# A change to a kernel

A Trainium2 kernel in raw Bass. Each change is traced through the code before it is run; then its result is given, and at the end why.

## The inputs

From the reference program:

~~~python
kernel_name = 'mk_dlrm_tower_d1_rec_r8_9a1bc7'
~~~

The reference program's inputs, by name, type and shape:

~~~text
dense_ctx: float32 [1024, 16]
ids: int32 [1024, 32]
tbl_0: float32 [125000, 16]
tbl_1: float32 [12500, 16]
tbl_2: float32 [125000, 16]
tbl_3: float32 [1000, 16]
tbl_4: float32 [1250, 16]
tbl_5: float32 [1250, 16]
tbl_6: float32 [1000, 16]
tbl_7: float32 [12500, 16]
tbl_8: float32 [12500, 16]
tbl_9: float32 [125000, 16]
tbl_10: float32 [12500, 16]
tbl_11: float32 [1250, 16]
tbl_12: float32 [12500, 16]
tbl_13: float32 [12500, 16]
tbl_14: float32 [125000, 16]
tbl_15: float32 [125000, 16]
tbl_16: float32 [1250, 16]
tbl_17: float32 [1000, 16]
tbl_18: float32 [12500, 16]
tbl_19: float32 [12500, 16]
tbl_20: float32 [12500, 16]
tbl_21: float32 [125000, 16]
tbl_22: float32 [1000, 16]
tbl_23: float32 [1000, 16]
tbl_24: float32 [125000, 16]
tbl_25: float32 [125000, 16]
tbl_26: float32 [1000, 16]
tbl_27: float32 [1000, 16]
tbl_28: float32 [1000, 16]
tbl_29: float32 [125000, 16]
tbl_30: float32 [1250, 16]
tbl_31: float32 [1000, 16]
W_top1: float32 [208, 512]
b_top1: float32 [512]
W_top2: float32 [512, 256]
b_top2: float32 [256]
W_top3: float32 [256, 1]
L0_rec_W0: float32 [32, 32, 64]
L0_rec_W1: float32 [32, 64, 64]
L0_rec_W2: float32 [32, 64, 64]
~~~

## The kernel

This version passes the check below.

~~~python
from contextlib import ExitStack
import concourse.bass as bass
from concourse import mybir
F32 = mybir.dt.float32
BF16 = mybir.dt.bfloat16
I32 = mybir.dt.int32
ALU = mybir.AluOpType
ACT = mybir.ActivationFunctionType
AXX = mybir.AxisListType.X
P = 128
BATCH, FIELDS, DIM, UNITS = 1024, 32, 16, 64
QUADS = 4
PAIRS = 16
JS = BATCH // PAIRS // QUADS
GCOLS = JS * DIM
COLS = QUADS * GCOLS
HALF = COLS // 2
ROWS = HALF // DIM
SUMS = 5
SQ = 2 * SUMS
TS, SS = FIELDS // 4, UNITS // 32
RING = 4
BANKS = 4
GATHERED = 16 * JS
REPLICATED = 16 * 4
STACKED = 16 * QUADS
LOOPS = (PAIRS - 2) // 2
MLP1, MLP2 = 512, 256
def cin_tower(nc, ids, base, table, pick, w0_ab, w0, w1, w2, dense, wt1, bt1, wt2, bt2, wt3, out):
    ctx = ExitStack()
    with ctx:
        def sb(name, shape, dt=F32):
            return ctx.enter_context(nc.sbuf_tensor(name, shape, dt))
        def sem(name):
            return ctx.enter_context(nc.semaphore(name))
        ids_sb = sb("ids_sb", [P, BATCH // QUADS], I32)
        base_sb = sb("base_sb", [P, 1], I32)
        rows_sb = sb("rows_sb", [P, BATCH // QUADS], I32)
        emb = [sb(f"emb{b}", [P, GCOLS]) for b in range(2)]
        rest = sb("rest", [P, GCOLS])
        split = sb("split", [P, 3, GCOLS], BF16)
        stack = [sb(f"stack{b}", [3 * FIELDS, COLS], BF16) for b in range(2)]
        xrep = [sb(f"xrep{b}", [P, TS, COLS]) for b in range(2)]
        x_dram = nc.dram_tensor("x_scratch", (2, FIELDS, COLS), F32, kind="Internal").ap()
        pick_sb = sb("pick_sb", [3 * FIELDS, SUMS * P], BF16)
        w0_sb = sb("w0_sb", [P, SUMS, UNITS])
        w1_sb = sb("w1_sb", [P, TS, SS, UNITS])
        w2_sb = sb("w2_sb", [P, TS, SS, UNITS])
        squares = sb("squares", [P, SUMS, COLS])
        prod = [sb(f"prod{r}", [P, SS, COLS]) for r in range(RING)]
        y = [sb(f"y{n}", [P, HALF]) for n in range(3)]
        yrep1 = sb("yrep1", [P, SS, COLS])
        yrep2 = [sb(f"yrep2_{b}", [P, SS, COLS]) for b in range(2)]
        zt = sb("zt", [P, 3, PAIRS * ROWS])
        pick_f = prod[0][0:3 * FIELDS, 0, 0:SUMS * P]
        w0_a = prod[1][:, 0, 0:4 * UNITS]
        w0_b = prod[1][:, 0, 4 * UNITS:8 * UNITS]
        w0_diag = prod[1][0:FIELDS, 1, 0:UNITS]
        w0_rsum = prod[1][0:FIELDS, 1, UNITS:2 * UNITS]
        w0_csum = prod[1][0:FIELDS, 1, 2 * UNITS:3 * UNITS]
        w0_rows = prod[2][0:FIELDS, :, :].rearrange("m s n -> m (s n)")
        w0_cols = prod[3][0:FIELDS, :, :].rearrange("m s n -> m (s n)")
        wt1_sb = sb("wt1_sb", [P, 3, MLP1])
        wtd_sb = sb("wtd_sb", [DIM, MLP1])
        wt2_sb = sb("wt2_sb", [P, MLP1 // P, MLP2])
        wt3_sb = sb("wt3_sb", [P, MLP2 // P])
        bt1_sb = sb("bt1_sb", [P, MLP1 // P])
        bt2_sb = sb("bt2_sb", [P, MLP2 // P])
        dense_sb = sb("dense_sb", [DIM, 2, PAIRS * ROWS])
        h1 = xrep[0][:, 0:4, :].rearrange("p k (c n) -> p k c n", c=2)
        h2 = xrep[1][:, 0:2, :].rearrange("p k (c n) -> p k c n", c=2)
        score = yrep1[0:1, 0, :]
        acc = [ctx.enter_context(nc.psum_tensor(f"acc{n}", [P, HALF], F32)) for n in range(3)]
        sums = [ctx.enter_context(nc.psum_tensor(f"sums{n}", [P, HALF], F32)) for n in range(BANKS)]
        ids_in = sem("ids_in")
        rows_ready = sem("rows_ready")
        gathered = [sem(f"gathered{b}") for b in range(2)]
        split_step = sem("split_step")
        stack_in = [sem(f"stack_in{b}") for b in range(2)]
        x_stored = [sem(f"x_stored{b}") for b in range(2)]
        xrep_in = [[sem(f"xrep_in{b}_{t}") for t in range(TS)] for b in range(2)]
        pick_in = sem("pick_in")
        pick_ready = sem("pick_ready")
        w0_in = sem("w0_in")
        w0_step = sem("w0_step")
        w12_in = sem("w12_in")
        mlp_in = sem("mlp_in")
        sums_ready = sem("sums_ready")
        squared = sem("squared")
        layer0_done = sem("layer0_done")
        relued = [sem(f"relued{n}") for n in range(3)]
        reduced = [sem(f"reduced{n}") for n in range(3)]
        yrep1_in = sem("yrep1_in")
        yrep2_in = [sem(f"yrep2_in{b}") for b in range(2)]
        prod_ready = sem("prod_ready")
        prod_used = sem("prod_used")
        h1_done = sem("h1_done")
        h1_ready = sem("h1_ready")
        h2_done = sem("h2_done")
        h2_ready = sem("h2_ready")
        y_done = sem("y_done")
        y_ready = sem("y_ready")
        out_stored = sem("out_stored")
        def uses(half, par, ahead):
            return half + (par + ahead) // 2 + 1
        block = ctx.enter_context(nc.Block())
        @block.gpsimd
        def _(pool):
            pool.wait_ge(ids_in, 32)
            nc.gpsimd.tensor_tensor(rows_sb[:], ids_sb[:], base_sb[:].to_broadcast([P, BATCH // QUADS]),
                                    ALU.add).then_inc(rows_ready, 1)
            pool.wait_ge(rows_ready, 1)
            for p in range(PAIRS):
                par = p % 2
                if p >= 2:
                    pool.wait_ge(x_stored[par], 16 * (p // 2))
                    pool.wait_ge(split_step, 4 * (p - 1))
                for j in range(JS):
                    nc.gpsimd.indirect_dma_start(
                        emb[par][:, j * DIM:j * DIM + DIM], None, table,
                        bass.IndirectOffsetOnAxis(ap=rows_sb[:, JS * p + j:JS * p + j + 1], axis=0),
                    ).then_inc(gathered[par], 16)
                now = emb[par][:]
                pool.wait_ge(gathered[par], GATHERED * (p // 2 + 1))
                if p >= 1:
                    pool.wait_ge(stack_in[1 - par], STACKED * ((p + 1) // 2))
                nc.gpsimd.tensor_copy(split[:, 0, :], now).then_inc(split_step, 1)
                pool.wait_ge(split_step, 4 * p + 1)
                nc.gpsimd.tensor_tensor(rest[:], now, split[:, 0, :], ALU.subtract).then_inc(split_step, 1)
                pool.wait_ge(split_step, 4 * p + 2)
                nc.gpsimd.tensor_copy(split[:, 1, :], rest[:]).then_inc(split_step, 1)
                pool.wait_ge(split_step, 4 * p + 3)
                nc.gpsimd.tensor_tensor(split[:, 2, :], rest[:], split[:, 1, :], ALU.subtract).then_inc(split_step, 1)
        @block.sync
        def _(sp):
            def store_x(p, par, half):
                sp.wait_ge(gathered[par], GATHERED * (half + 1))
                sp.dma_start(x_dram[par].rearrange("m (q x) -> q m x", q=QUADS), emb[par][:]
                             ).then_inc(x_stored[par], 16)
            def load_stack(p, par, half):
                sp.wait_ge(split_step, 4 * p + 4)
                for q in range(QUADS):
                    sp.dma_start(stack[par][:, GCOLS * q:GCOLS * q + GCOLS],
                                 split[FIELDS * q:FIELDS * q + FIELDS, :, :]).then_inc(stack_in[par], 16)
            def load_xrep(p, par, half, before):
                sp.wait_ge(x_stored[par], 16 * (half + 1))
                sp.nop(nofuse=True)
                for t in range(TS):
                    if before is not None:
                        sp.wait_ge(prod_ready, before + t + 1)
                    src = x_dram[par:par + 1, 4 * t:4 * t + 4, :].to_broadcast([32, 4, COLS])
                    sp.dma_start(xrep[par][:, t, :], src).then_inc(xrep_in[par][t], 16)
            sp.dma_start(ids_sb[:], ids).then_inc(ids_in, 16)
            sp.dma_start(base_sb[:], base).then_inc(ids_in, 16)
            sp.dma_start(w0_a, w0_ab[:, 0, :]).then_inc(w0_in, 16)
            sp.dma_start(w0_b, w0_ab[:, 1, :]).then_inc(w0_in, 16)
            sp.dma_start(w0_diag, bass.AP(w0.tensor, w0.offset, [[(FIELDS + 1) * UNITS, FIELDS], [1, UNITS]])
                         ).then_inc(w0_in, 16)
            sp.dma_start(w0_rows, w0.rearrange("m h k -> m (h k)")).then_inc(w0_in, 16)
            sp.dma_start(w0_cols.rearrange("h (m k) -> h m k", k=UNITS), w0.rearrange("m h k -> h m k")
                         ).then_inc(w0_in, 16)
            store_x(0, 0, 0)
            load_stack(0, 0, 0)
            load_xrep(0, 0, 0, None)
            store_x(1, 1, 0)
            load_stack(1, 1, 0)
            load_xrep(1, 1, 0, None)
            sp.wait_ge(prod_ready, TS)
            store_x(2, 0, 1)
            load_stack(2, 0, 1)
            with sp.Fori(0, LOOPS - 1) as i:
                for par in (1, 0):
                    p = 2 * i + 2 - par
                    half = i + 1 - par
                    load_xrep(p + 1, 1 - par, half + par, 16 * p)
                    store_x(p + 2, par, half + 1)
                    load_stack(p + 2, par, half + 1)
            p = PAIRS - 3
            load_xrep(p + 1, 0, p // 2 + 1, 16 * p)
            store_x(p + 2, 1, p // 2 + 1)
            load_stack(p + 2, 1, p // 2 + 1)
            p = PAIRS - 2
            load_xrep(p + 1, 1, p // 2, 16 * p)
            sp.wait_ge(y_ready, 1)
            sp.dma_start(out, score).then_inc(out_stored, 16)
            sp.wait_ge(out_stored, 16)
        @block.scalar
        def _(act):
            def replicate(dst, src, arrived):
                pitch = src.ap[0][0]
                for s in range(SS):
                    for c in range(2):
                        act.dma_start(dst[:, s, HALF * c:HALF * c + HALF],
                                      bass.AP(src.tensor, src.offset + (UNITS * c + 32 * s) * pitch,
                                              [[pitch, 32], [0, 4], [1, HALF]])).then_inc(arrived, 16)
            def squares_of(p, par):
                if not (isinstance(p, int) and p < 1):
                    act.wait_ge(layer0_done, p)
                for i in range(SQ):
                    k, c = i // 2, i % 2
                    n = P if k < SUMS - 1 else FIELDS
                    act.wait_ge(sums_ready, SQ * p + i + 1)
                    nc.scalar.activation(squares[0:n, k, HALF * c:HALF * c + HALF],
                                         sums[(SQ * par + i) % BANKS][0:n, :], ACT.Square).then_inc(squared, 1)
            def relu0(p):
                act.wait_ge(layer0_done, p + 1)
                if not (isinstance(p, int) and p < 1):
                    act.wait_ge(reduced[0], p)
                    act.wait_ge(yrep1_in, REPLICATED * p)
                nc.scalar.activation(y[0][:], acc[0][:], ACT.Relu).then_inc(relued[0], 1)
                act.wait_ge(relued[0], p + 1)
                if not (isinstance(p, int) and p < 1):
                    act.wait_ge(prod_ready, 16 * (p - 1) if not (isinstance(p, int) and p == 1) else TS)
                replicate(yrep1, y[0][:], yrep1_in)
            def relu1(p, par, half):
                act.wait_ge(prod_used, 16 * p if not (isinstance(p, int) and p < 1) else TS)
                if not (isinstance(p, int) and p < 1):
                    act.wait_ge(reduced[1], p)
                    act.wait_ge(yrep2_in[1 - par], REPLICATED * uses(half, par, -1))
                nc.scalar.activation(y[1][:], acc[1][:], ACT.Relu).then_inc(relued[1], 1)
                act.wait_ge(relued[1], p + 1)
                if not (isinstance(p, int) and p < 2):
                    act.wait_ge(prod_ready, 16 * p - 8)
                replicate(yrep2[par], y[1][:], yrep2_in[par])
            def relu2(p, used):
                act.wait_ge(prod_used, used)
                if not (isinstance(p, int) and p < 1):
                    act.wait_ge(reduced[2], p)
                nc.scalar.activation(y[2][:], acc[2][:], ACT.Relu).then_inc(relued[2], 1)
            act.dma_start(pick_f, pick).then_inc(pick_in, 16)
            act.dma_start(w1_sb[:].rearrange("p t s k -> p (t s k)"), w1).then_inc(w12_in, 16)
            act.dma_start(w2_sb[:].rearrange("p t s k -> p (t s k)"), w2).then_inc(w12_in, 16)
            for c in range(2):
                act.dma_start(wt1_sb[UNITS * c:UNITS * c + UNITS],
                              wt1[0:3 * UNITS].rearrange("(l k) n -> k l n", k=UNITS)).then_inc(mlp_in, 16)
            act.dma_start(wtd_sb[:], wt1[3 * UNITS:3 * UNITS + DIM]).then_inc(mlp_in, 16)
            act.dma_start(wt2_sb[:], wt2.rearrange("(t p) n -> p t n", p=P)).then_inc(mlp_in, 16)
            act.dma_start(wt3_sb[:], wt3).then_inc(mlp_in, 16)
            act.dma_start(bt1_sb[:], bt1).then_inc(mlp_in, 16)
            act.dma_start(bt2_sb[:], bt2).then_inc(mlp_in, 16)
            act.dma_start(dense_sb[:].rearrange("f c n -> f (c n)"), dense).then_inc(mlp_in, 16)
            squares_of(0, 0)
            relu0(0)
            squares_of(1, 1)
            relu1(0, 0, 0)
            relu0(1)
            with act.Fori(0, LOOPS) as i:
                for par in (1, 0):
                    p = 2 * i + 2 - par
                    half = i + 1 - par
                    squares_of(p + 1, 1 - par)
                    relu1(p, par, half)
                    relu0(p + 1)
                    relu2(p - 1, 16 * p + 8)
            last = PAIRS - 1
            relu1(last, 1, last // 2)
            relu2(last - 1, 16 * last + 8)
            relu2(last, 16 * last + 16)
            act.wait_ge(mlp_in, 16 * 8)
            for m in range(MLP1 // P):
                for c in range(2):
                    act.wait_ge(h1_done, 2 * m + c + 1)
                    nc.scalar.activation(h1[:, m, c, :], (acc + sums)[(2 * m + c) % 6][:], ACT.Relu,
                                         bias=bt1_sb[:, m:m + 1]).then_inc(h1_ready, 1)
            for m in range(MLP2 // P):
                for c in range(2):
                    act.wait_ge(h2_done, 2 * m + c + 1)
                    nc.scalar.activation(h2[:, m, c, :], (acc + sums)[(2 + 2 * m + c) % 6][:], ACT.Relu,
                                         bias=bt2_sb[:, m:m + 1]).then_inc(h2_ready, 1)
            act.wait_ge(y_done, 1)
            for c in range(2):
                last_copy = nc.scalar.copy(score[:, HALF * c:HALF * c + HALF], acc[c][0:1, :])
            last_copy.then_inc(y_ready, 1)
        @block.vector
        def _(dve):
            def products(at, t, xr, yr):
                if not (isinstance(at, int) and at < RING):
                    dve.wait_ge(prod_used, at - RING + 1)
                nc.vector.tensor_tensor(prod[t % RING][:], xr[:, t:t + 1, :].to_broadcast([P, SS, COLS]), yr[:],
                                        ALU.mult).then_inc(prod_ready, 1)
            def reduce_d(n, p):
                dve.wait_ge(relued[n], p + 1)
                nc.vector.tensor_reduce(zt[:, n, bass.ds(p * ROWS, ROWS)],
                                        y[n][:].rearrange("p (r d) -> p r d", d=DIM), AXX,
                                        ALU.add).then_inc(reduced[n], 1)
            def layer1(p, par, half, at, y2=True):
                dve.wait_ge(yrep1_in, REPLICATED * (p + 1))
                for t in range(TS):
                    dve.wait_ge(xrep_in[par][t], 16 * (half + 1))
                    products(at + t, t, xrep[par], yrep1)
                    if t == 2 and y2:
                        reduce_d(2, p - 2)
            def layer2(p, par, half, at, y1, y0):
                dve.wait_ge(yrep2_in[par], REPLICATED * (half + 1))
                for t in range(TS):
                    products(at + t, t, xrep[par], yrep2[par])
                    if t == 1 and y1 is not None:
                        reduce_d(1, y1)
                    if t == 5 and y0 is not None:
                        reduce_d(0, y0)
            dve.wait_ge(pick_in, 16)
            nc.vector.tensor_copy(pick_sb[:], pick_f).then_inc(pick_ready, 1)
            dve.wait_ge(w0_in, 16 * 5)
            pairs_w = w0_sb[:, 0:4, :].rearrange("p u k -> p (u k)")
            diag_w = w0_sb[0:FIELDS, 4, :]
            nc.vector.tensor_tensor(w0_a, w0_a, w0_b, ALU.add).then_inc(w0_step, 1)
            nc.vector.tensor_reduce(w0_rsum, w0_rows.rearrange("m (h k) -> m k h", k=UNITS), AXX,
                                    ALU.add).then_inc(w0_step, 1)
            nc.vector.tensor_reduce(w0_csum, w0_cols.rearrange("h (m k) -> h k m", k=UNITS), AXX,
                                    ALU.add).then_inc(w0_step, 1)
            dve.wait_ge(w0_step, 3)
            nc.vector.tensor_scalar_mul(pairs_w, w0_a, 0.5).then_inc(w0_step, 1)
            nc.vector.tensor_tensor(w0_rsum, w0_rsum, w0_csum, ALU.add).then_inc(w0_step, 1)
            dve.wait_ge(w0_step, 5)
            nc.vector.tensor_scalar_mul(w0_sb[96:128, 3, :], w0_sb[96:128, 3, :], 0.5).then_inc(w0_step, 1)
            nc.vector.tensor_scalar_mul(w0_rsum, w0_rsum, -0.5).then_inc(w0_step, 1)
            dve.wait_ge(w0_step, 7)
            nc.vector.scalar_tensor_tensor(out=diag_w, in0=w0_diag, scalar=2.0, in1=w0_rsum, op0=ALU.mult,
                                           op1=ALU.add).then_inc(w0_step, 1)
            dve.wait_ge(w0_step, 8)
            reduce_d(0, 0)
            layer1(0, 0, 0, 0, y2=False)
            reduce_d(1, 0)
            reduce_d(0, 1)
            layer1(1, 1, 0, TS, y2=False)
            layer2(0, 0, 0, 2 * TS, 1, 2)
            layer1(2, 0, 1, 3 * TS)
            layer2(1, 1, 0, 4 * TS, 2, 3)
            with dve.Fori(1, LOOPS) as i:
                for par in (1, 0):
                    p = 2 * i + 2 - par
                    half = i + 1 - par
                    layer1(p, par, half, 16 * p - 8)
                    layer2(p - 1, 1 - par, half + par - 1, 16 * p, p, p + 1)
            last = PAIRS - 1
            layer1(last, 1, last // 2, 16 * last - 8)
            layer2(last - 1, 0, last // 2, 16 * last, last, None)
            dve.wait_ge(yrep2_in[1], REPLICATED * (last // 2 + 1))
            for t in range(TS):
                products(16 * last + 8 + t, t, xrep[1], yrep2[1])
                if t == 2:
                    reduce_d(2, last - 1)
            reduce_d(2, last)
        @block.tensor
        def _(pe):
            def pair_sums(p, par, k):
                for c in range(2):
                    i = 2 * k + c
                    if not (isinstance(p, int) and SQ * p + i < BANKS):
                        pe.wait_ge(squared, SQ * p + i - BANKS + 1)
                    n = P if k < SUMS - 1 else FIELDS
                    nc.tensor.matmul(sums[(SQ * par + i) % BANKS][0:n, :], pick_sb[:, P * k:P * k + n],
                                     stack[par][:, HALF * c:HALF * c + HALF], start=True,
                                     stop=True).then_inc(sums_ready, 1)
            def layer0(p, k):
                if k == 0 and not (isinstance(p, int) and p < 1):
                    pe.wait_ge(relued[0], p)
                pe.wait_ge(squared, SQ * p + 2 * k + 2)
                n = P if k < SUMS - 1 else FIELDS
                for c in range(2):
                    mm = nc.tensor.matmul(acc[0][UNITS * c:UNITS * c + UNITS, :], w0_sb[0:n, k, :],
                                          squares[0:n, k, HALF * c:HALF * c + HALF], start=(k == 0),
                                          stop=(k == SUMS - 1))
                if k == SUMS - 1:
                    mm.then_inc(layer0_done, 1)
            def contract(at, t, w, to):
                pe.wait_ge(prod_ready, at + t + 1)
                for s in range(SS):
                    for c in range(2):
                        mm = nc.tensor.matmul(to[UNITS * c:UNITS * c + UNITS, :], w[:, t, s, :],
                                              prod[t % RING][:, s, HALF * c:HALF * c + HALF],
                                              start=(t == 0 and s == 0), stop=(t == TS - 1 and s == SS - 1))
                    if s == SS - 1:
                        mm.then_inc(prod_used, 1)
            def layer1(p, at, par_next):
                if not (isinstance(p, int) and p < 1):
                    pe.wait_ge(relued[1], p)
                for t in range(TS):
                    contract(at, t, w1_sb, acc[1])
                    if t == 0 and par_next is not None:
                        pe.wait_ge(stack_in[par_next[0]], STACKED * par_next[1])
                    if t < SUMS and par_next is not None:
                        pair_sums(p + 1, par_next[0], t)
            def layer2(p, at, next_pair):
                if not (isinstance(p, int) and p < 1):
                    pe.wait_ge(relued[2], p)
                for t in range(TS):
                    contract(at, t, w2_sb, acc[2])
                    if next_pair is not None:
                        for k in ((0, 1), (2, 3), (4,))[t] if t < 3 else ():
                            layer0(next_pair, k)
            pe.wait_ge(pick_ready, 1)
            pe.wait_ge(stack_in[0], STACKED)
            pe.wait_ge(w0_step, 8)
            for k in range(SUMS):
                pair_sums(0, 0, k)
                if k:
                    layer0(0, k - 1)
            layer0(0, SUMS - 1)
            pe.wait_ge(w12_in, 32)
            layer1(0, 0, (1, 1))
            for k in range(SUMS):
                layer0(1, k)
            layer1(1, TS, (0, 2))
            layer2(0, 2 * TS, 2)
            layer1(2, 3 * TS, (1, 2))
            layer2(1, 4 * TS, 3)
            with pe.Fori(1, LOOPS) as i:
                for par in (1, 0):
                    p = 2 * i + 2 - par
                    half = i + 1 - par
                    layer1(p, 16 * p - 8, (1 - par, uses(half, par, 1)))
                    layer2(p - 1, 16 * p, p + 1)
            last = PAIRS - 1
            layer1(last, 16 * last - 8, None)
            layer2(last - 1, 16 * last, None)
            layer2(last, 16 * last + 8, None)
            banks = acc + sums
            pe.wait_ge(mlp_in, 16 * 8)
            pe.wait_ge(relued[2], PAIRS)
            for n in range(3):
                pe.wait_ge(reduced[n], PAIRS)
            for m in range(MLP1 // P):
                for n in range(4):
                    for c in range(2):
                        i = 2 * m + c
                        if n == 0 and i >= 6:
                            pe.wait_ge(h1_ready, i - 5)
                        lhs = wt1_sb[UNITS * c:UNITS * c + UNITS, n] if n < 3 else wtd_sb[:]
                        rhs = zt[UNITS * c:UNITS * c + UNITS, n, :] if n < 3 else dense_sb[:, c, :]
                        mm = nc.tensor.matmul(banks[i % 6][:], lhs[:, P * m:P * m + P], rhs, start=(n == 0),
                                              stop=(n == 3))
                        if n == 3:
                            mm.then_inc(h1_done, 1)
            for m in range(MLP2 // P):
                for c in range(2):
                    i = 2 * m + c
                    pe.wait_ge(h1_ready, 7 + c)
                    for k in range(MLP1 // P):
                        mm = nc.tensor.matmul(banks[(2 + i) % 6][:], wt2_sb[:, k, P * m:P * m + P], h1[:, k, c, :],
                                              start=(k == 0), stop=(k == MLP1 // P - 1))
                    mm.then_inc(h2_done, 1)
            pe.wait_ge(h2_ready, 4)
            for c in range(2):
                for k in range(MLP2 // P):
                    mm = nc.tensor.matmul(acc[c][0:1, :], wt3_sb[:, k:k + 1], h2[:, k, c, :], start=(k == 0),
                                          stop=(k == MLP2 // P - 1))
            mm.then_inc(y_done, 1)
def kernel(**inputs):
    import numpy as np
    import concourse.bacc as bacc
    from concourse.bass_utils import run_bass_kernel_spmd
    x = {k: np.asarray(v) for k, v in inputs.items()}
    tables = [x[f"tbl_{f}"] for f in range(FIELDS)]
    starts = np.cumsum([0] + [t.shape[0] for t in tables[:-1]]).astype(np.int32)
    pick = np.zeros((FIELDS, 3, SUMS, P), np.float32)
    m = np.arange(FIELDS)
    first, second = [], []
    for u in range(4):
        for i in range(4):
            h = (m + 4 * u + i + 1) % FIELDS
            pick[m, :, u, FIELDS * i + m] = 1.0
            pick[h, :, u, FIELDS * i + m] = 1.0
            first.append(m)
            second.append(h)
    pick[m, :, 4, m] = 1.0
    first, second = np.concatenate(first), np.concatenate(second)
    w0 = x["L0_rec_W0"]
    w0_ab = np.stack([w0[first, second], w0[second, first]]).reshape(2, 4, P, UNITS).transpose(2, 0, 1, 3)
    def product_weights(w):
        return w.reshape(TS, 4, SS, 32, UNITS).transpose(3, 1, 0, 2, 4).reshape(P, TS * SS * UNITS)
    arrays = {
        "ids": x["ids"].reshape(BATCH // QUADS, P).T,
        "base": np.tile(starts, QUADS).reshape(P, 1),
        "table": np.concatenate(tables, axis=0),
        "pick": pick.reshape(3 * FIELDS, SUMS * P),
        "w0_ab": w0_ab.reshape(P, 2, 4 * UNITS),
        "w0": w0,
        "w1": product_weights(x["L0_rec_W1"]),
        "w2": product_weights(x["L0_rec_W2"]),
        "dense": x["dense_ctx"].reshape(PAIRS, JS, 2, 2, DIM).transpose(4, 2, 0, 3, 1).reshape(DIM, BATCH),
        "wt1": x["W_top1"],
        "bt1": x["b_top1"].reshape(MLP1 // P, P).T,
        "wt2": x["W_top2"],
        "bt2": x["b_top2"].reshape(MLP2 // P, P).T,
        "wt3": x["W_top3"].reshape(MLP2 // P, P).T,
    }
    arrays = {k: np.ascontiguousarray(v) for k, v in arrays.items()}
    nc = bacc.Bacc("TRN2", target_bir_lowering=False, num_devices=1)
    args = [nc.dram_tensor(f"in_{k}", v.shape, mybir.dt.from_np(v.dtype), kind="ExternalInput").ap()
            for k, v in arrays.items()]
    out = nc.dram_tensor("out_score", (1, BATCH), F32, kind="ExternalOutput").ap()
    cin_tower(nc, *args, out)
    got = run_bass_kernel_spmd(nc, [{f"in_{k}": v for k, v in arrays.items()}], core_ids=[0]).results[0]["out_score"]
    return got.reshape(2, PAIRS, 2, JS).transpose(1, 3, 0, 2).reshape(BATCH, 1)
~~~

## The check

Each version is built for the chip and then run in the instruction-level simulator with its race detector on. The run must end, and the outputs must be finite and agree with the reference within bounds. A version can fail by a data race, a semaphore race, a deadlock, NaN or inf, wrong values, a read of memory that it has not written, or a refusal by the build. The simulator fills memory that was never written with NaN and refuses most reads of bytes that still belong to an earlier tile.

## Change 1, to the kernel above

~~~diff
--- before.py
+++ after.py
@@ -20,12 +20,13 @@
 SQ = 2 * SUMS
 TS, SS = FIELDS // 4, UNITS // 32
 RING = 4
-BANKS = 4
+BANKS = 2
 GATHERED = 16 * JS
 REPLICATED = 16 * 4
 STACKED = 16 * QUADS
 LOOPS = (PAIRS - 2) // 2
 MLP1, MLP2 = 512, 256
+GROUP = 2 * BATCH // PAIRS
 def cin_tower(nc, ids, base, table, pick, w0_ab, w0, w1, w2, dense, wt1, bt1, wt2, bt2, wt3, out):
     ctx = ExitStack()
     with ctx:
@@ -36,10 +37,8 @@
         ids_sb = sb("ids_sb", [P, BATCH // QUADS], I32)
         base_sb = sb("base_sb", [P, 1], I32)
         rows_sb = sb("rows_sb", [P, BATCH // QUADS], I32)
-        emb = [sb(f"emb{b}", [P, GCOLS]) for b in range(2)]
-        rest = sb("rest", [P, GCOLS])
-        split = sb("split", [P, 3, GCOLS], BF16)
-        stack = [sb(f"stack{b}", [3 * FIELDS, COLS], BF16) for b in range(2)]
+        emb = [sb(f"emb{b}", [P, 3, GCOLS]) for b in range(2)]
+        stack = [sb(f"stack{b}", [3 * FIELDS, COLS]) for b in range(2)]
         xrep = [sb(f"xrep{b}", [P, TS, COLS]) for b in range(2)]
         x_dram = nc.dram_tensor("x_scratch", (2, FIELDS, COLS), F32, kind="Internal").ap()
         pick_sb = sb("pick_sb", [3 * FIELDS, SUMS * P], BF16)
@@ -51,7 +50,7 @@
         y = [sb(f"y{n}", [P, HALF]) for n in range(3)]
         yrep1 = sb("yrep1", [P, SS, COLS])
         yrep2 = [sb(f"yrep2_{b}", [P, SS, COLS]) for b in range(2)]
-        zt = sb("zt", [P, 3, PAIRS * ROWS])
+        zt = sb("zt", [P, 3, PAIRS, ROWS])
         pick_f = prod[0][0:3 * FIELDS, 0, 0:SUMS * P]
         w0_a = prod[1][:, 0, 0:4 * UNITS]
         w0_b = prod[1][:, 0, 4 * UNITS:8 * UNITS]
@@ -60,18 +59,20 @@
         w0_csum = prod[1][0:FIELDS, 1, 2 * UNITS:3 * UNITS]
         w0_rows = prod[2][0:FIELDS, :, :].rearrange("m s n -> m (s n)")
         w0_cols = prod[3][0:FIELDS, :, :].rearrange("m s n -> m (s n)")
-        wt1_sb = sb("wt1_sb", [P, 3, MLP1])
-        wtd_sb = sb("wtd_sb", [DIM, MLP1])
+        wt1_sb = sb("wt1_sb", [P, 2, MLP1])
         wt2_sb = sb("wt2_sb", [P, MLP1 // P, MLP2])
         wt3_sb = sb("wt3_sb", [P, MLP2 // P])
         bt1_sb = sb("bt1_sb", [P, MLP1 // P])
         bt2_sb = sb("bt2_sb", [P, MLP2 // P])
-        dense_sb = sb("dense_sb", [DIM, 2, PAIRS * ROWS])
-        h1 = xrep[0][:, 0:4, :].rearrange("p k (c n) -> p k c n", c=2)
-        h2 = xrep[1][:, 0:2, :].rearrange("p k (c n) -> p k c n", c=2)
-        score = yrep1[0:1, 0, :]
+        feat = sb("feat", [P, 2, GROUP])
+        h1 = sb("h1", [P, MLP1 // P, GROUP])
+        h2 = sb("h2", [P, MLP2 // P, GROUP])
+        score = sb("score", [1, BATCH])
         acc = [ctx.enter_context(nc.psum_tensor(f"acc{n}", [P, HALF], F32)) for n in range(3)]
         sums = [ctx.enter_context(nc.psum_tensor(f"sums{n}", [P, HALF], F32)) for n in range(BANKS)]
+        h1_acc = ctx.enter_context(nc.psum_tensor("h1_acc", [P, MLP1 // P, GROUP], F32))
+        h2_acc = ctx.enter_context(nc.psum_tensor("h2_acc", [P, 4, GROUP], F32))
+        score_acc = ctx.enter_context(nc.psum_tensor("score_acc", [P, 4, GROUP], F32))
         ids_in = sem("ids_in")
         rows_ready = sem("rows_ready")
         gathered = [sem(f"gathered{b}") for b in range(2)]
@@ -94,15 +95,18 @@
         yrep2_in = [sem(f"yrep2_in{b}") for b in range(2)]
         prod_ready = sem("prod_ready")
         prod_used = sem("prod_used")
+        feat_in = sem("feat_in")
         h1_done = sem("h1_done")
         h1_ready = sem("h1_ready")
         h2_done = sem("h2_done")
         h2_ready = sem("h2_ready")
-        y_done = sem("y_done")
-        y_ready = sem("y_ready")
+        score_done = sem("score_done")
+        score_ready = sem("score_ready")
         out_stored = sem("out_stored")
         def uses(half, par, ahead):
             return half + (par + ahead) // 2 + 1
+        def upper(x):
+            return x.bitcast(BF16)[:, 1::2]
         block = ctx.enter_context(nc.Block())
         @block.gpsimd
         def _(pool):
@@ -114,34 +118,30 @@
                 par = p % 2
                 if p >= 2:
                     pool.wait_ge(x_stored[par], 16 * (p // 2))
-                    pool.wait_ge(split_step, 4 * (p - 1))
+                    pool.wait_ge(stack_in[par], STACKED * (p // 2))
                 for j in range(JS):
                     nc.gpsimd.indirect_dma_start(
-                        emb[par][:, j * DIM:j * DIM + DIM], None, table,
+                        emb[par][:, 0, j * DIM:j * DIM + DIM], None, table,
                         bass.IndirectOffsetOnAxis(ap=rows_sb[:, JS * p + j:JS * p + j + 1], axis=0),
                     ).then_inc(gathered[par], 16)
-                now = emb[par][:]
-                pool.wait_ge(gathered[par], GATHERED * (p // 2 + 1))
                 if p >= 1:
-                    pool.wait_ge(stack_in[1 - par], STACKED * ((p + 1) // 2))
-                nc.gpsimd.tensor_copy(split[:, 0, :], now).then_inc(split_step, 1)
-                pool.wait_ge(split_step, 4 * p + 1)
-                nc.gpsimd.tensor_tensor(rest[:], now, split[:, 0, :], ALU.subtract).then_inc(split_step, 1)
-                pool.wait_ge(split_step, 4 * p + 2)
-                nc.gpsimd.tensor_copy(split[:, 1, :], rest[:]).then_inc(split_step, 1)
-                pool.wait_ge(split_step, 4 * p + 3)
-                nc.gpsimd.tensor_tensor(split[:, 2, :], rest[:], split[:, 1, :], ALU.subtract).then_inc(split_step, 1)
+                    pool.wait_ge(gathered[par], GATHERED * (p // 2 + 1))
+                    for part in range(2):
+                        if part == 1:
+                            pool.wait_ge(split_step, 2 * p + 1)
+                        nc.gpsimd.tensor_tensor(emb[par][:, part + 1, :], emb[par][:, part, :],
+                                                upper(emb[par][:, part, :]), ALU.subtract).then_inc(split_step, 1)
         @block.sync
         def _(sp):
             def store_x(p, par, half):
                 sp.wait_ge(gathered[par], GATHERED * (half + 1))
-                sp.dma_start(x_dram[par].rearrange("m (q x) -> q m x", q=QUADS), emb[par][:]
+                sp.dma_start(x_dram[par].rearrange("m (q x) -> q m x", q=QUADS), emb[par][:, 0, :]
                              ).then_inc(x_stored[par], 16)
             def load_stack(p, par, half):
-                sp.wait_ge(split_step, 4 * p + 4)
+                sp.wait_ge(split_step, 2 * p + 2)
                 for q in range(QUADS):
                     sp.dma_start(stack[par][:, GCOLS * q:GCOLS * q + GCOLS],
-                                 split[FIELDS * q:FIELDS * q + FIELDS, :, :]).then_inc(stack_in[par], 16)
+                                 emb[par][FIELDS * q:FIELDS * q + FIELDS, :, :]).then_inc(stack_in[par], 16)
             def load_xrep(p, par, half, before):
                 sp.wait_ge(x_stored[par], 16 * (half + 1))
                 sp.nop(nofuse=True)
@@ -150,6 +150,25 @@
                         sp.wait_ge(prod_ready, before + t + 1)
                     src = x_dram[par:par + 1, 4 * t:4 * t + 4, :].to_broadcast([32, 4, COLS])
                     sp.dma_start(xrep[par][:, t, :], src).then_inc(xrep_in[par][t], 16)
+            def load_z01(g):
+                for n in range(2):
+                    for c in range(2):
+                        sp.dma_start(feat[UNITS * n:UNITS * n + UNITS, 0, :].rearrange(
+                            "k (p c r) -> k c p r", p=2, c=2)[:, c],
+                            zt[UNITS * c:UNITS * c + UNITS, n, bass.ds(2 * g, 2), :]).then_inc(feat_in, 16)
+            def load_z2(g):
+                for c in range(2):
+                    sp.dma_start(feat[0:UNITS, 1, :].rearrange("k (p c r) -> k c p r", p=2, c=2)[:, c],
+                                 zt[UNITS * c:UNITS * c + UNITS, 2, bass.ds(2 * g, 2), :]).then_inc(feat_in, 16)
+                sp.dma_start(feat[UNITS:UNITS + DIM, 1, :], dense[:, bass.ds(g * GROUP, GROUP)]).then_inc(feat_in, 16)
+            def load_features(g):
+                sp.wait_ge(reduced[2], 2 * g + 2)
+                sp.nop(nofuse=True)
+                if not (isinstance(g, int) and g < 1):
+                    sp.wait_ge(h1_done, g)
+                    sp.nop(nofuse=True)
+                load_z01(g)
+                load_z2(g)
             sp.dma_start(ids_sb[:], ids).then_inc(ids_in, 16)
             sp.dma_start(base_sb[:], base).then_inc(ids_in, 16)
             sp.dma_start(w0_a, w0_ab[:, 0, :]).then_inc(w0_in, 16)
@@ -168,21 +187,35 @@
             sp.wait_ge(prod_ready, TS)
             store_x(2, 0, 1)
             load_stack(2, 0, 1)
-            with sp.Fori(0, LOOPS - 1) as i:
+            for p in (1, 2):
+                load_xrep(p + 1, 1 - p % 2, (p + 1) // 2, 16 * p)
+                store_x(p + 2, p % 2, p // 2 + 1)
+                load_stack(p + 2, p % 2, p // 2 + 1)
+            with sp.Fori(1, LOOPS - 1) as i:
                 for par in (1, 0):
                     p = 2 * i + 2 - par
                     half = i + 1 - par
                     load_xrep(p + 1, 1 - par, half + par, 16 * p)
                     store_x(p + 2, par, half + 1)
                     load_stack(p + 2, par, half + 1)
+                    if par == 1:
+                        load_features(i - 1)
             p = PAIRS - 3
             load_xrep(p + 1, 0, p // 2 + 1, 16 * p)
             store_x(p + 2, 1, p // 2 + 1)
             load_stack(p + 2, 1, p // 2 + 1)
+            load_features(PAIRS // 2 - 3)
             p = PAIRS - 2
             load_xrep(p + 1, 1, p // 2, 16 * p)
-            sp.wait_ge(y_ready, 1)
-            sp.dma_start(out, score).then_inc(out_stored, 16)
+            load_features(PAIRS // 2 - 2)
+            g = PAIRS // 2 - 1
+            sp.wait_ge(reduced[1], PAIRS)
+            sp.wait_ge(h1_done, g)
+            load_z01(g)
+            sp.wait_ge(reduced[2], PAIRS)
+            load_z2(g)
+            sp.wait_ge(score_ready, PAIRS // 2)
+            sp.dma_start(out, score[:]).then_inc(out_stored, 16)
             sp.wait_ge(out_stored, 16)
         @block.scalar
         def _(act):
@@ -227,50 +260,67 @@
                 if not (isinstance(p, int) and p < 1):
                     act.wait_ge(reduced[2], p)
                 nc.scalar.activation(y[2][:], acc[2][:], ACT.Relu).then_inc(relued[2], 1)
+            def rectify_h1(g):
+                act.wait_ge(h1_done, g + 1)
+                if not (isinstance(g, int) and g < 1):
+                    act.wait_ge(h2_done, g)
+                for m in range(MLP1 // P):
+                    nc.scalar.activation(h1[:, m, :], h1_acc[:, m, :], ACT.Relu,
+                                         bias=bt1_sb[:, m:m + 1]).then_inc(h1_ready, 1)
+            def rectify_h2(g):
+                act.wait_ge(h2_done, g + 1)
+                if not (isinstance(g, int) and g < 1):
+                    act.wait_ge(score_done, g)
+                for m in range(MLP2 // P):
+                    nc.scalar.activation(h2[:, m, :], h2_acc[:, m, :], ACT.Relu,
+                                         bias=bt2_sb[:, m:m + 1]).then_inc(h2_ready, 1)
+            def keep_score(g):
+                act.wait_ge(score_done, g + 1)
+                nc.scalar.copy(score[:, bass.ds(g * GROUP, GROUP)], score_acc[0:1, 0, :]).then_inc(score_ready, 1)
             act.dma_start(pick_f, pick).then_inc(pick_in, 16)
             act.dma_start(w1_sb[:].rearrange("p t s k -> p (t s k)"), w1).then_inc(w12_in, 16)
             act.dma_start(w2_sb[:].rearrange("p t s k -> p (t s k)"), w2).then_inc(w12_in, 16)
-            for c in range(2):
-                act.dma_start(wt1_sb[UNITS * c:UNITS * c + UNITS],
-                              wt1[0:3 * UNITS].rearrange("(l k) n -> k l n", k=UNITS)).then_inc(mlp_in, 16)
-            act.dma_start(wtd_sb[:], wt1[3 * UNITS:3 * UNITS + DIM]).then_inc(mlp_in, 16)
+            act.dma_start(wt1_sb[:, 0, :], wt1[0:P]).then_inc(mlp_in, 16)
+            act.dma_start(wt1_sb[0:UNITS + DIM, 1, :], wt1[P:P + UNITS + DIM]).then_inc(mlp_in, 16)
             act.dma_start(wt2_sb[:], wt2.rearrange("(t p) n -> p t n", p=P)).then_inc(mlp_in, 16)
             act.dma_start(wt3_sb[:], wt3).then_inc(mlp_in, 16)
             act.dma_start(bt1_sb[:], bt1).then_inc(mlp_in, 16)
             act.dma_start(bt2_sb[:], bt2).then_inc(mlp_in, 16)
-            act.dma_start(dense_sb[:].rearrange("f c n -> f (c n)"), dense).then_inc(mlp_in, 16)
             squares_of(0, 0)
             relu0(0)
             squares_of(1, 1)
             relu1(0, 0, 0)
             relu0(1)
-            with act.Fori(0, LOOPS) as i:
+            for p in (1, 2):
+                squares_of(p + 1, 1 - p % 2)
+                relu1(p, p % 2, p // 2)
+                relu0(p + 1)
+                relu2(p - 1, 16 * p + 8)
+            act.wait_ge(mlp_in, 16 * 6)
+            with act.Fori(1, LOOPS) as i:
                 for par in (1, 0):
                     p = 2 * i + 2 - par
                     half = i + 1 - par
                     squares_of(p + 1, 1 - par)
+                    if par == 0:
+                        rectify_h1(i - 1)
                     relu1(p, par, half)
                     relu0(p + 1)
+                    if par == 0:
+                        rectify_h2(i - 1)
+                        keep_score(i - 1)
                     relu2(p - 1, 16 * p + 8)
             last = PAIRS - 1
+            g = PAIRS // 2 - 2
             relu1(last, 1, last // 2)
+            rectify_h1(g)
             relu2(last - 1, 16 * last + 8)
+            rectify_h2(g)
+            keep_score(g)
             relu2(last, 16 * last + 16)
-            act.wait_ge(mlp_in, 16 * 8)
-            for m in range(MLP1 // P):
-                for c in range(2):
-                    act.wait_ge(h1_done, 2 * m + c + 1)
-                    nc.scalar.activation(h1[:, m, c, :], (acc + sums)[(2 * m + c) % 6][:], ACT.Relu,
-                                         bias=bt1_sb[:, m:m + 1]).then_inc(h1_ready, 1)
-            for m in range(MLP2 // P):
-                for c in range(2):
-                    act.wait_ge(h2_done, 2 * m + c + 1)
-                    nc.scalar.activation(h2[:, m, c, :], (acc + sums)[(2 + 2 * m + c) % 6][:], ACT.Relu,
-                                         bias=bt2_sb[:, m:m + 1]).then_inc(h2_ready, 1)
-            act.wait_ge(y_done, 1)
-            for c in range(2):
-                last_copy = nc.scalar.copy(score[:, HALF * c:HALF * c + HALF], acc[c][0:1, :])
-            last_copy.then_inc(y_ready, 1)
+            rectify_h1(g + 1)
+            rectify_h2(g + 1)
+            keep_score(g + 1)
         @block.vector
         def _(dve):
             def products(at, t, xr, yr):
@@ -280,7 +330,7 @@
                                         ALU.mult).then_inc(prod_ready, 1)
             def reduce_d(n, p):
                 dve.wait_ge(relued[n], p + 1)
-                nc.vector.tensor_reduce(zt[:, n, bass.ds(p * ROWS, ROWS)],
+                nc.vector.tensor_reduce(zt[:, n, bass.ds(p, 1), :].rearrange("u o r -> u (o r)"),
                                         y[n][:].rearrange("p (r d) -> p r d", d=DIM), AXX,
                                         ALU.add).then_inc(reduced[n], 1)
             def layer1(p, par, half, at, y2=True):
@@ -318,6 +368,13 @@
             nc.vector.scalar_tensor_tensor(out=diag_w, in0=w0_diag, scalar=2.0, in1=w0_rsum, op0=ALU.mult,
                                            op1=ALU.add).then_inc(w0_step, 1)
             dve.wait_ge(w0_step, 8)
+            for part in range(2):
+                if part == 0:
+                    dve.wait_ge(gathered[0], GATHERED)
+                else:
+                    dve.wait_ge(split_step, 1)
+                nc.vector.tensor_tensor(emb[0][:, part + 1, :], emb[0][:, part, :], upper(emb[0][:, part, :]),
+                                        ALU.subtract).then_inc(split_step, 1)
             reduce_d(0, 0)
             layer1(0, 0, 0, 0, y2=False)
             reduce_d(1, 0)
@@ -350,7 +407,7 @@
                         pe.wait_ge(squared, SQ * p + i - BANKS + 1)
                     n = P if k < SUMS - 1 else FIELDS
                     nc.tensor.matmul(sums[(SQ * par + i) % BANKS][0:n, :], pick_sb[:, P * k:P * k + n],
-                                     stack[par][:, HALF * c:HALF * c + HALF], start=True,
+                                     upper(stack[par][:, HALF * c:HALF * c + HALF]), start=True,
                                      stop=True).then_inc(sums_ready, 1)
             def layer0(p, k):
                 if k == 0 and not (isinstance(p, int) and p < 1):
@@ -372,7 +429,29 @@
                                               start=(t == 0 and s == 0), stop=(t == TS - 1 and s == SS - 1))
                     if s == SS - 1:
                         mm.then_inc(prod_used, 1)
-            def layer1(p, at, par_next):
+            def hidden1(g):
+                pe.wait_ge(feat_in, 16 * 7 * (g + 1))
+                for m in range(MLP1 // P):
+                    for k, n in ((0, P), (1, UNITS + DIM)):
+                        mm = nc.tensor.matmul(h1_acc[:, m, :], wt1_sb[0:n, k, P * m:P * m + P], feat[0:n, k, :],
+                                              start=(k == 0), stop=(k == 1))
+                mm.then_inc(h1_done, 1)
+            def hidden2(g):
+                pe.wait_ge(h1_ready, MLP1 // P * (g + 1))
+                for m in range(MLP2 // P):
+                    for k in range(MLP1 // P):
+                        mm = nc.tensor.matmul(h2_acc[:, m, :], wt2_sb[:, k, P * m:P * m + P], h1[:, k, :],
+                                              start=(k == 0), stop=(k == MLP1 // P - 1))
+                mm.then_inc(h2_done, 1)
+            def scores(g):
+                pe.wait_ge(h2_ready, MLP2 // P * (g + 1))
+                if not (isinstance(g, int) and g < 1):
+                    pe.wait_ge(score_ready, g)
+                for k in range(MLP2 // P):
+                    mm = nc.tensor.matmul(score_acc[0:1, 0, :], wt3_sb[:, k:k + 1], h2[:, k, :], start=(k == 0),
+                                          stop=(k == MLP2 // P - 1))
+                mm.then_inc(score_done, 1)
+            def layer1(p, at, par_next, group=None):
                 if not (isinstance(p, int) and p < 1):
                     pe.wait_ge(relued[1], p)
                 for t in range(TS):
@@ -381,7 +460,9 @@
                         pe.wait_ge(stack_in[par_next[0]], STACKED * par_next[1])
                     if t < SUMS and par_next is not None:
                         pair_sums(p + 1, par_next[0], t)
-            def layer2(p, at, next_pair):
+                    if t == 5 and group is not None:
+                        hidden1(group)
+            def layer2(p, at, next_pair, group=None):
                 if not (isinstance(p, int) and p < 1):
                     pe.wait_ge(relued[2], p)
                 for t in range(TS):
@@ -389,6 +470,10 @@
                     if next_pair is not None:
                         for k in ((0, 1), (2, 3), (4,))[t] if t < 3 else ():
                             layer0(next_pair, k)
+                    if t == 3 and group is not None:
+                        hidden2(group)
+                    if t == 5 and group is not None:
+                        scores(group)
             pe.wait_ge(pick_ready, 1)
             pe.wait_ge(stack_in[0], STACKED)
             pe.wait_ge(w0_step, 8)
@@ -405,47 +490,21 @@
             layer2(0, 2 * TS, 2)
             layer1(2, 3 * TS, (1, 2))
             layer2(1, 4 * TS, 3)
+            pe.wait_ge(mlp_in, 16 * 6)
             with pe.Fori(1, LOOPS) as i:
                 for par in (1, 0):
                     p = 2 * i + 2 - par
                     half = i + 1 - par
-                    layer1(p, 16 * p - 8, (1 - par, uses(half, par, 1)))
-                    layer2(p - 1, 16 * p, p + 1)
+                    group = i - 1 if par == 0 else None
+                    layer1(p, 16 * p - 8, (1 - par, uses(half, par, 1)), group)
+                    layer2(p - 1, 16 * p, p + 1, group)
             last = PAIRS - 1
-            layer1(last, 16 * last - 8, None)
-            layer2(last - 1, 16 * last, None)
+            layer1(last, 16 * last - 8, None, last // 2 - 1)
+            layer2(last - 1, 16 * last, None, last // 2 - 1)
             layer2(last, 16 * last + 8, None)
-            banks = acc + sums
-            pe.wait_ge(mlp_in, 16 * 8)
-            pe.wait_ge(relued[2], PAIRS)
-            for n in range(3):
-                pe.wait_ge(reduced[n], PAIRS)
-            for m in range(MLP1 // P):
-                for n in range(4):
-                    for c in range(2):
-                        i = 2 * m + c
-                        if n == 0 and i >= 6:
-                            pe.wait_ge(h1_ready, i - 5)
-                        lhs = wt1_sb[UNITS * c:UNITS * c + UNITS, n] if n < 3 else wtd_sb[:]
-                        rhs = zt[UNITS * c:UNITS * c + UNITS, n, :] if n < 3 else dense_sb[:, c, :]
-                        mm = nc.tensor.matmul(banks[i % 6][:], lhs[:, P * m:P * m + P], rhs, start=(n == 0),
-                                              stop=(n == 3))
-                        if n == 3:
-                            mm.then_inc(h1_done, 1)
-            for m in range(MLP2 // P):
-                for c in range(2):
-                    i = 2 * m + c
-                    pe.wait_ge(h1_ready, 7 + c)
-                    for k in range(MLP1 // P):
-                        mm = nc.tensor.matmul(banks[(2 + i) % 6][:], wt2_sb[:, k, P * m:P * m + P], h1[:, k, c, :],
-                                              start=(k == 0), stop=(k == MLP1 // P - 1))
-                    mm.then_inc(h2_done, 1)
-            pe.wait_ge(h2_ready, 4)
-            for c in range(2):
-                for k in range(MLP2 // P):
-                    mm = nc.tensor.matmul(acc[c][0:1, :], wt3_sb[:, k:k + 1], h2[:, k, c, :], start=(k == 0),
-                                          stop=(k == MLP2 // P - 1))
-            mm.then_inc(y_done, 1)
+            hidden1(last // 2)
+            hidden2(last // 2)
+            scores(last // 2)
 def kernel(**inputs):
     import numpy as np
     import concourse.bacc as bacc
@@ -478,7 +537,7 @@
         "w0": w0,
         "w1": product_weights(x["L0_rec_W1"]),
         "w2": product_weights(x["L0_rec_W2"]),
-        "dense": x["dense_ctx"].reshape(PAIRS, JS, 2, 2, DIM).transpose(4, 2, 0, 3, 1).reshape(DIM, BATCH),
+        "dense": x["dense_ctx"].reshape(PAIRS, JS, QUADS, DIM).transpose(3, 0, 2, 1).reshape(DIM, BATCH),
         "wt1": x["W_top1"],
         "bt1": x["b_top1"].reshape(MLP1 // P, P).T,
         "wt2": x["W_top2"],
@@ -492,4 +551,4 @@
     out = nc.dram_tensor("out_score", (1, BATCH), F32, kind="ExternalOutput").ap()
     cin_tower(nc, *args, out)
     got = run_bass_kernel_spmd(nc, [{f"in_{k}": v for k, v in arrays.items()}], core_ids=[0]).results[0]["out_score"]
-    return got.reshape(2, PAIRS, 2, JS).transpose(1, 3, 0, 2).reshape(BATCH, 1)
+    return got.reshape(PAIRS, QUADS, JS).transpose(0, 2, 1).reshape(BATCH, 1)
~~~

### Trace

1. Hunks in order.
 - Constants: `BANKS` 4 to 2; `GROUP` = 2·1024/16 = 128.
 - Buffers: `rest` and `split` go, `emb` becomes [P,3,256] fp32, `stack` fp32, `zt` is reshaped, `wt1_sb` is [P,2,512], and `feat`, `h1`, `h2`, `score` are new.
 - PSUM: `h1_acc`, `h2_acc`, `score_acc` are added.
 - Semaphores: `feat_in`, `score_done`, `score_ready`; `split_step` now advances by 2 per pair.
 - Pool: it splits only pairs p >= 1, in place in `emb`.
 - SP: it copies features per group of two pairs. Trips p = 1, 2 are peeled.
 - Scalar: `rectify_h1`, `rectify_h2`, `keep_score` are interleaved with the pairs.
 - Vector: it splits pair 0.
 - PE: `upper(stack)` is the moving operand; `hidden1`, `hidden2`, `scores` run inside `layer1` and `layer2`.
 - Host: `dense` and the output order change.

2. Space. PSUM: 3 `acc` + 2 `sums` + three new tensors of 4·128·4 = 2048 bytes each make 8 banks exactly. In SBUF, `emb` + `stack` grow from 8704 with `rest`/`split` to 14336, the new MLP buffers add 8192, and `wt1_sb`, `wtd_sb`, `dense_sb` give back 8192. The whole is about 199200 bytes per partition against about 212992 usable, so it fits.

3. The split's arithmetic. `x.bitcast(BF16)[:, 1::2]` takes the high halfword, which is x truncated. x minus that is exact, and three truncated pieces of 8 bits cover a 24-bit significand. Rows of `stack` are 3m + part, as `pick` reshaped from (FIELDS, 3, ...) expects. The bf16 operand starts at a 2-byte multiple, which the Trainium skill's SBUF page allows. Values hold if the order holds.

4. Who increments `split_step`? Vector does it twice for pair 0, with `dve.wait_ge(split_step, 1)` between. Pool at p=1 waits only `gathered[1]` >= 256, then its part 0 increments. No Pool wait requires `split_step` >= 2 before that increment. Vector's wait for 1 could therefore be met by Pool. SP's `sp.wait_ge(split_step, 2)` for pair 0 could be met by one increment from each, before `emb[0][:, 2, :]` exists. Nothing printed orders them. In likely timing Pool issues 32 gathers before its first split, so Vector is probably ahead; still, the order is unproven and this is a semaphore-race candidate. It stays open.

5. `sums` with two banks. In `pair_sums`, i=2 waits `squared` >= 10p+1 and i=3 waits 10p+2; bank index i%2, since 10·par is even. Scalar runs `squares_of(p+1)` before `relu1(p)`, so these waits can be met during `layer1(p)`. Closed.

6. Features. For g=0 SP waits `reduced[2]` >= 2 at i=1, after `load_xrep(4, ...)` has seen `prod_ready` up to 56. Vector's `layer1(3)` reduces pair 1 at t=2, ahead of that. The earlier reductions into `zt[:, 0]` and `zt[:, 1]` precede it in Vector's strict FIFO queue. For g=5, `load_features(PAIRS // 2 - 3)` also waits `h1_done` >= 5, met by `hidden1(4)` in `layer1(12)`. Seven DMAs give 112 per group, and `hidden1` waits 112(g+1). Column order p, c, r is p, quad, j, matching `reshape(PAIRS, QUADS, JS)`; `dense` is transposed to the same order.

7. Reuse of the MLP buffers. `hidden1(g)` overwrites `h1_acc` after `hidden2(g-1)` waited `h1_ready` >= 4g. `rectify_h1(g)` overwrites `h1` after `h2_done` >= g. `hidden2(g)` follows `scores(g-1)`, which waited `h2_ready` >= 2g. `score_acc` is held by `score_ready` >= g. All are ordered.

8. Does the steady loop progress? First trip i=1, par=0, p=4, group 0. PE: `hidden1(0)` after t=5 of `layer1(4)`, `hidden2(0)` after t=3 and `scores(0)` after t=5 of `layer2(3)`. Scalar: `squares_of(5)`, `rectify_h1(0)`, `relu1(4)` at `prod_used` 64, `relu0(5)` at `layer0_done` 6, which PE gives at t=2 of `layer2(3)`, then `rectify_h2(0)`, `keep_score(0)`, and only then `relu2(3)` at `prod_used` 72. PE at t=5 has reached 70 and needs `h2_ready` 2, which Scalar supplies without needing 72. A middle trip i=4, p=10 has the same order, with `relu2(9)` at 168 last. So does the last trip i=6, p=14: `relu2(13)` at 232. The loop runs.

9. Epilogue, last = 15. PE calls `layer1(last, 16 * last - 8, None, last // 2 - 1)`, group 6, bringing `prod_used` to 240, with `hidden1(6)` after t=5. Then `layer2(last - 1, 16 * last, None, last // 2 - 1)`: contracts t=0..3 bring 244, then `hidden2(6)` waits `h1_ready` >= 28. Scalar passed `relu1(15)` at 240 and runs `rectify_h1(6)`, which supplies 28.

10. Next PE contracts t=4 and t=5, `prod_used` = 246, and calls `scores(6)`: `pe.wait_ge(h2_ready, MLP2 // P * (g + 1))` = 14. Only `rectify_h2(6)` supplies increments 13 and 14. Could Scalar reach it? Its printed order is `rectify_h1(g)`, `relu2(last - 1, 16 * last + 8)`, `rectify_h2(g)`. The middle call waits `prod_used` >= 248.

11. Is 248 reachable without PE? Increments of `prod_used` come only from `contract`, one per t; 247 and 248 are t=6 and t=7 of this same `layer2(14)`, after `scores(6)` in PE's program. PE holds at 246 for `h2_ready` 14, and Scalar holds for 248 with `h2_ready` at 12. Neither has another supplier. The loop put `rectify_h2` ahead of `relu2`; the epilogue reversed it. SP then waits for `reduced[2]` 16 for ever.

12. Remaining places. The final `hidden1(7)`, `hidden2(7)` and `scores(7)` are unreachable. `mlp_in` has six DMAs for 16·6. `wt1_sb[0:80, 1, :]` and `feat[0:80, 1, :]` are written over exactly the rows read.

13. Weighing. The cycle between `scores(6)` and `relu2(14)` closes on every schedule. The unordered `split_step` increments of step 4 come earlier in the run and may be reported first, but the wrong crossing is only possible, with likely timing against it. The forecast is a hang in the epilogue, with a semaphore race on `split_step` as the alternative.

Verdict before the run: it deadlocks (chance of passing: 2 in 100).

### Result

The version failed with a semaphore race.

~~~text
SemaphoreRace: Pool (I-152) increments semaphore 104:split_step from 2 to 3 and is not ordered after DVE (I-1680)'s wait for it >= 1, which can be met by DVE (I-1678) (incremented it to 1) and also by this update: on hardware the wait may pass after either.
~~~

## Why change 1 failed

Another version passed the same check. Against the failing version:

~~~diff
--- before.py
+++ after.py
@@ -76,6 +76,7 @@
         ids_in = sem("ids_in")
         rows_ready = sem("rows_ready")
         gathered = [sem(f"gathered{b}") for b in range(2)]
+        split_first = sem("split_first")
         split_step = sem("split_step")
         stack_in = [sem(f"stack_in{b}") for b in range(2)]
         x_stored = [sem(f"x_stored{b}") for b in range(2)]
@@ -128,7 +129,7 @@
                     pool.wait_ge(gathered[par], GATHERED * (p // 2 + 1))
                     for part in range(2):
                         if part == 1:
-                            pool.wait_ge(split_step, 2 * p + 1)
+                            pool.wait_ge(split_step, 2 * p - 1)
                         nc.gpsimd.tensor_tensor(emb[par][:, part + 1, :], emb[par][:, part, :],
                                                 upper(emb[par][:, part, :]), ALU.subtract).then_inc(split_step, 1)
         @block.sync
@@ -138,7 +139,10 @@
                 sp.dma_start(x_dram[par].rearrange("m (q x) -> q m x", q=QUADS), emb[par][:, 0, :]
                              ).then_inc(x_stored[par], 16)
             def load_stack(p, par, half):
-                sp.wait_ge(split_step, 2 * p + 2)
+                if isinstance(p, int) and p < 1:
+                    sp.wait_ge(split_first, 2)
+                else:
+                    sp.wait_ge(split_step, 2 * p)
                 for q in range(QUADS):
                     sp.dma_start(stack[par][:, GCOLS * q:GCOLS * q + GCOLS],
                                  emb[par][FIELDS * q:FIELDS * q + FIELDS, :, :]).then_inc(stack_in[par], 16)
@@ -314,9 +318,9 @@
             g = PAIRS // 2 - 2
             relu1(last, 1, last // 2)
             rectify_h1(g)
-            relu2(last - 1, 16 * last + 8)
             rectify_h2(g)
             keep_score(g)
+            relu2(last - 1, 16 * last + 8)
             relu2(last, 16 * last + 16)
             rectify_h1(g + 1)
             rectify_h2(g + 1)
@@ -372,9 +376,9 @@
                 if part == 0:
                     dve.wait_ge(gathered[0], GATHERED)
                 else:
-                    dve.wait_ge(split_step, 1)
+                    dve.wait_ge(split_first, 1)
                 nc.vector.tensor_tensor(emb[0][:, part + 1, :], emb[0][:, part, :], upper(emb[0][:, part, :]),
-                                        ALU.subtract).then_inc(split_step, 1)
+                                        ALU.subtract).then_inc(split_first, 1)
             reduce_d(0, 0)
             layer1(0, 0, 0, 0, y2=False)
             reduce_d(1, 0)
~~~

The change gave `split_step` a second incrementing engine. Vector splits pair 0 with two increments, guarded by `dve.wait_ge(split_step, 1)` between them. Pool splits the later pairs. At p=1 Pool's part 0 waits only for `gathered[1]` to reach 256 before it increments.

In the reported run I-1678 raised the value to 1, and Pool's I-152 then took it from 2 to 3. Nothing orders I-152 after Vector's wait (I-1680) or after I-1678, the increment that the wait counted, so that increment could equally have been what meets the wait. The rule behind the message: a wait that a second update can also meet is a race, whatever order the run took, when that update is ordered neither after the wait nor after the increments that the wait counted. In the passing kernel Pool was the only engine to increment `split_step`.

The repair cures it. Vector's two increments, its wait and SP's pair-0 wait move to `split_first`. The thresholds left on `split_step` drop by two: Pool's to `2 * p - 1`, and SP's for the later pairs to `2 * p`.

A chip could be harmed. An early Pool increment lets Vector read `emb[0][:, 1, :]` without waiting for its own write, and the Vector page says the DRAIN does not make that safe. SP's wait for 2 could also pass on one increment from each engine, before part 2 of pair 0 is written. Not run.

The trace in hindsight. Step 4 reached the cause: "No Pool wait requires `split_step` >= 2 before that increment. Vector's wait for 1 could therefore be met by Pool." It then turned to "likely timing" and left the matter open. Step 13 ranked it below the hang because "the wrong crossing is only possible". That assumed, unchecked, that the detector needs the crossing to occur. The message shows otherwise: the value was already 2 when Pool incremented, and the race was still reported.

The missing order is certain from the code. Before Pool's part 0 at p=1 stands only `pool.wait_ge(gathered[par], GATHERED * (p // 2 + 1))`, beyond the gathers' own waits. The semaphore is also used at the start of the run, whereas the hang needs pair 15.

Steps 9 to 11 recount correctly: PE stands at 246 for `h2_ready` 14 while Scalar holds for 248. That hang was not run in this version. The passing version does not have it, because `relu2(last - 1, 16 * last + 8)` now follows `keep_score(g)`. The step 2 sums also recount correctly.

To carry over. When a change moves some increments of a counting semaphore to a second engine, check for every wait that each increment it is not meant to count is ordered after it or after the increments it counts; under this detector an increment ordered after neither, and able to help meet the wait in place of a counted one, fails even if the run's timing is benign, so rank it by where it stands in the run.
